# A change to a kernel

A Trainium2 kernel in Tile for eight cores. Each change is traced through the code before it is run; then its result is given, and at the end why.

## The inputs

From the reference program:

~~~python
kernel_name = 'mk_seq_preln_d1_jaxref_r4_9c2d89'
~~~

The reference program's inputs, by name, type and shape, before any split over the cores:

~~~text
L0_attn_x: bfloat16 [2, 2048, 256]
L0_attn_W_qkv_v: bfloat16 [64, 256]
L0_attn_W_qkv_u: bfloat16 [768, 64]
L0_attn_W_o_v: bfloat16 [64, 256]
L0_attn_W_o_u: bfloat16 [256, 64]
L0_ffn_gate_w: bfloat16 [8, 256]
L0_ffn_expert_bias: bfloat16 [8]
L0_ffn_w_up: bfloat16 [8, 352, 256]
L0_ffn_w_down: bfloat16 [8, 256, 352]
L0_ffn_shared_w_up: bfloat16 [352, 256]
L0_ffn_shared_w_down: bfloat16 [256, 352]
~~~

## The kernel

This version passes the check below.

~~~python
from concourse import mybir
import concourse.bass as bass
from concourse.masks import make_identity
from concourse.kernels.custom_comms.mesh import tile_mesh_allgather_device
BF = mybir.dt.bfloat16
F32 = mybir.dt.float32
ALU = mybir.AluOpType
AF = mybir.ActivationFunctionType
AX = mybir.AxisListType
C = 256
H = 16
E = 8
HID = 352
HP = 384
NS = 64
EPS = 1e-5
SHIFT = 65.0
LO, HI = 1e-30, 1e30
PF = None
GROUP = [list(range(8))]
def input_shard_spec():
    return {
        "L0_attn_x": ("core_a", ("core_b", "hbm"), None),
        "L0_ffn_w_up": (("core_a", "core_b", "hbm"), None, None),
        "L0_ffn_w_down": (("core_a", "core_b", "hbm"), None, None),
    }
def kernel(tc, ins, outs):
    nc = tc.nc
    x = ins["L0_attn_x"]
    of = outs[0][:, :, :].flatten_outer_dims()
    with (
        tc.sbuf_pool(name="const", bufs=1) as cp,
        tc.sbuf_pool(name="work", bufs=2) as wp,
        tc.sbuf_pool(name="pp", bufs=7) as pp,
        tc.psum_pool(name="sc", bufs=1) as scp,
        tc.psum_pool(name="yp", bufs=1) as ypp,
        tc.psum_pool(name="ms", bufs=2) as msp,
    ):
        nc.scalar.preload_act_table_set("natural_log_exp_and_others")
        xs = cp.tile([128, 4, C], BF, name="xs")
        wqv_n = cp.tile([64, C], BF, name="wqv_n")
        nc.sync.dma_start(out=wqv_n[:], in_=ins["L0_attn_W_qkv_v"][:, :])
        nc.sync.dma_start(out=xs[:], in_=x[0, :, :].rearrange("(t p) f -> p t f", p=128))
        wqu_n = cp.tile([128, 6, 2, 64], BF, name="wqu_n")
        for d in range(2):
            nc.sync.dma_start(
                out=wqu_n[:, :, d, :], in_=ins["L0_attn_W_qkv_u"].rearrange("(a p) r -> p a r", p=128))
        up_n = cp.tile([128, 2, 3, C], BF, name="up_n")
        dn_n = cp.tile([128, 2, 2, HP], BF, name="dn_n")
        for i, (u, d) in enumerate((
                (ins["L0_ffn_w_up"][0], ins["L0_ffn_w_down"][0]),
                (ins["L0_ffn_shared_w_up"], ins["L0_ffn_shared_w_down"]))):
            nc.sync.dma_start(out=up_n[:, i, 0:2, :], in_=u[0:256, :].rearrange("(a p) f -> p a f", p=128))
            nc.sync.dma_start(out=up_n[0:96, i, 2, :], in_=u[256:352, :])
            nc.sync.dma_start(out=dn_n[:, i, :, 0:HID], in_=d[:, :].rearrange("(a p) f -> p a f", p=128))
        wov_n = cp.tile([64, C], BF, name="wov_n")
        nc.sync.dma_start(out=wov_n[:], in_=ins["L0_attn_W_o_v"][:, :])
        wou_n = cp.tile([128, 2, 64], BF, name="wou_n")
        nc.sync.dma_start(out=wou_n[:], in_=ins["L0_attn_W_o_u"].rearrange("(a p) r -> p a r", p=128))
        gw_n = cp.tile([8, C], BF, name="gw_n")
        nc.sync.dma_start(out=gw_n[:], in_=ins["L0_ffn_gate_w"][:, :])
        eb = cp.tile([128, E], BF, name="eb")
        nc.sync.dma_start(out=eb[:], in_=ins["L0_ffn_expert_bias"][:].unsqueeze(0).broadcast_to([128, E]))
        ident = cp.tile([128, 128], BF, name="ident")
        make_identity(nc, ident[:])
        epsc = cp.tile([128, 1], F32, name="epsc")
        nc.vector.memset(epsc[:], EPS)
        negm = cp.tile([128, 128], BF, name="negm")
        nc.vector.memset(negm[:], -1.0 / C)
        wz = cp.tile([128, 512], BF, name="wz")
        nc.vector.memset(wz[:], 0.0)
        wqp = cp.tile([128, 4, 4, 32], BF, name="wqp")
        wkp = cp.tile([128, 4, 4, 32], BF, name="wkp")
        nc.vector.memset(wqp[:], 0.0)
        nc.vector.memset(wkp[:], 0.0)
        ind = cp.tile([128, 1], F32, name="ind")
        nc.vector.memset(ind[:], 0.0)
        for j in range(4):
            nc.vector.memset(ind[32 * j:32 * j + 1, :], 1.0)
        ksbd = cp.tile([128, 4, 4, NS], BF, name="ksbd")
        qbd = cp.tile([128, 4, 4, 4, 128], BF, name="qbd")
        nc.vector.memset(qbd[:, 0, :, :, :], 0.0)
        msel = cp.tile([128, 4, 4, 4, 32], BF, name="msel")
        nc.gpsimd.memset(msel[:, 0, :, :, :], 0.0)
        nc.gpsimd.memset(ksbd[:], 0.0)
        va = cp.tile([128, 16, H, 18], BF, name="va")
        nc.gpsimd.memset(va[:, :, :, 16:18], 1.0)
        nc.gpsimd.memset(up_n[96:128, :, 2, :], 0.0)
        nc.gpsimd.memset(dn_n[:, :, :, HID:HP], 0.0)
        def rf(i, n=1):
            return scp.tile([128, n * 512], F32, name=f"s{i}_{n}", offset=2048 * i)
        def rb(i):
            return scp.tile([128, 1024], BF, name=f"b{i}", offset=2048 * i)
        def ms_bf():
            return msp.tile([128, 1024], BF, name="msb", tag="ms")
        def ms_f():
            return msp.tile([128, 512], F32, name="msf", tag="ms")
        wqvT = cp.tile([128, 2, 64], BF, name="wqvT")
        wrow = cp.tile([128, 64], BF, name="wrow")
        wvT = cp.tile([128, C], BF, name="wvT")
        wovT = cp.tile([128, 2, 64], BF, name="wovT")
        wouT = cp.tile([64, C], BF, name="wouT")
        gwT = cp.tile([128, 2, E], BF, name="gwT")
        pw = ypp.tile([128, 512], F32, name="pw", tag="yp")
        def warm(n):
            for _ in range(n):
                nc.tensor.matmul(pw[:], negm[:], wz[:], start=True, stop=True)
        head = tc.manual_schedule(engines={mybir.EngineType.PE, mybir.EngineType.Activation, mybir.EngineType.DVE})
        head.__enter__()
        warm(4)
        stats = cp.tile([128, 4, 6], F32, name="stats")
        mv = cp.tile([128, 4, 2], F32, name="mv")
        lnv = cp.tile([128, 4], F32, name="lnv")
        rstd = cp.tile([128, 4], F32, name="rstd")
        hw = cp.tile([128, 4, 64], F32, name="hw")
        hl = cp.tile([128, 4, 2, 64], BF, name="hl")
        hT = cp.tile([128, 512], BF, name="hT")
        xT = cp.tile([128, 4, 2, 128], BF, name="xT")
        ps = rb(4)
        for k in range(2):
            nc.tensor.transpose(ps[:, k * 64:(k + 1) * 64], wqv_n[:, k * 128:(k + 1) * 128], ident[0:64, 0:64])
        nc.scalar.copy(wqvT[:].rearrange("p k r -> p (k r)"), ps[:, 0:128])
        for i in range(2):
            pst = rb(i)
            for t in (2 * i, 2 * i + 1):
                for k in range(2):
                    o = ((t - 2 * i) * 2 + k) * 128
                    nc.tensor.transpose(pst[:, o:o + 128], xs[:, t, k * 128:(k + 1) * 128], ident[:])
            if i == 0:
                ps = rf(3)
                for k in range(2):
                    nc.tensor.matmul(ps[:, 0:64], negm[:], wqvT[:, k, :], start=(k == 0), stop=(k == 1))
                nc.scalar.copy(wrow[:], ps[:, 0:64])
            nc.scalar.copy(xT[:, 2 * i:2 * i + 2, :, :].rearrange("p t k q -> p (t k q)"), pst[:, 0:512])
            for t in (2 * i, 2 * i + 1):
                nc.vector.bn_stats(stats[:, t, :], xs[:, t, :])
        for t in range(4):
            nc.vector.bn_aggr(mv[:, t, :], stats[:, t, :])
        nc.scalar.activation(lnv[:], mv[:, :, 1], AF.Ln, bias=epsc[:])
        nc.scalar.activation(rstd[:], lnv[:], AF.Exp, scale=-0.5)
        warm(1)
        ph = rf(3)
        for t in range(4):
            o = t * 64
            for k in range(2):
                nc.tensor.matmul(ph[:, o:o + 64], xT[:, t, k, :], wqvT[:, k, :], start=(k == 0), stop=False)
                nc.tensor.matmul(ph[:, o:o + 64], xT[:, t, k, :], wrow[:], start=False, stop=(k == 1))
        ps = rb(2)
        for a in range(6):
            nc.tensor.transpose(ps[:, a * 128:(a + 1) * 128], wqu_n[:, a, :, :].rearrange("p d r -> p (d r)"), ident[:])
        warm(2)
        nc.vector.tensor_tensor(hw[:], ph[:, 0:256].rearrange("p (t r) -> p t r", t=4),
                                rstd[:].unsqueeze(2).broadcast_to([128, 4, 64]), ALU.mult)
        nc.vector.tensor_copy(hl[:, :, 0, :], hw[:])
        nc.vector.tensor_tensor(hl[:, :, 1, :], hw[:], hl[:, :, 0, :], ALU.subtract)
        nc.vector.tensor_scalar(
            wqp[:, :, :, 1:17], ps[:, 0:256].rearrange("p (g j d) -> p g j d", g=4, j=4), 0.25, None, ALU.mult)
        nc.scalar.copy(wkp[:, :, :, 1:17], ps[:, 256:512].rearrange("p (g j d) -> p g j d", g=4, j=4))
        nc.scalar.copy(wvT[:], ps[:, 512:768])
        for i in range(2):
            pt2 = rb(i)
            for t in range(2):
                nc.tensor.transpose(pt2[:, t * 128:(t + 1) * 128], hl[:, 2 * i + t, :, :].rearrange("p a r -> p (a r)"), ident[:])
            (nc.scalar.copy if i else nc.vector.tensor_copy)(hT[:, i * 256:(i + 1) * 256], pt2[:, 0:256])
        warm(1)
        hall = cp.tile([128, 8, 512], BF, name="hall")
        tile_mesh_allgather_device(tc, hall[:], hT[:], "R p f -> S p R f", replica_groups=GROUP)
        for t in range(1, 4):
            nc.gpsimd.memset(qbd[:, t, :, :, :], 0.0)
            nc.gpsimd.memset(msel[:, t, :, :, :], 0.0)
        mneg = cp.tile([128, 4, H], F32, name="mneg")
        def q_raw(t, first=False):
            pq = [rf(4), rf(3)] if first else [ms_f()]
            n = 4 // len(pq)
            qc = wp.tile([128, 4, 128], BF, name="qc")
            for i, p in enumerate(pq):
                for g in range(n):
                    nc.tensor.matmul(p[:, g * 128:(g + 1) * 128], wqp[:, n * i + g, :, :], hT[:, t * 128:(t + 1) * 128], start=True, stop=True)
                (nc.scalar.copy if first and i == 0 else nc.vector.tensor_copy)(
                    qc[:, n * i:n * i + n, :], p[:, 0:n * 128].rearrange("p (g q) -> p g q", g=n))
            return qc
        def q_max(t, qc, hf):
            pss = ms_f()
            for g in (0, 1):
                nc.tensor.matmul(pss[:, g * 256:(g + 1) * 256], qc[:, 2 * hf + g, :], ksbd[:, 2 * hf + g, :, :], start=True, stop=True)
            nc.vector.tensor_reduce(mneg[:, t, 8 * hf:8 * hf + 8], pss[:, 0:512].rearrange("p (h s) -> p h s", h=8),
                                    axis=AX.X, op=ALU.max, negate=True)
            nc.vector.tensor_scalar(msel[:, t, 2 * hf:2 * hf + 2, :, 0], mneg[:, t, 8 * hf:8 * hf + 8].rearrange("p (g j) -> p g j", g=2),
                                    -SHIFT, None, ALU.add)
        def q_fin(t, g0, n, pq, cpy):
            one = bass.ds(t, 1)
            for g in range(g0, g0 + n):
                o = (g - g0) * 128
                nc.tensor.matmul(pq[:, o:o + 128], wqp[:, g, :, :], hT[:, bass.ds(t * 128, 128)], start=True, stop=False)
                nc.tensor.matmul(pq[:, o:o + 128], msel[:, one, g, :, :].rearrange("p o j d -> p (o j d)"), ident[:], start=False, stop=True)
            for j in range(4):
                cpy(qbd[32 * j:32 * j + 32, one, g0:g0 + n, j, :].rearrange("p o g q -> p (o g) q"),
                    pq[32 * j:32 * j + 32, 0:n * 128].rearrange("p (g q) -> p g q", g=n))
        def q_steps(t):
            s = {}
            return [lambda: s.update(qc=q_raw(t)), lambda: q_max(t, s["qc"], 0), lambda: q_max(t, s["qc"], 1), lambda: q_fin(t, 0, 4, ms_f(), nc.vector.tensor_copy)]
        kT = cp.tile([128, 4, 2048], BF, name="kT")
        hflat = hall[:].rearrange("p r f -> p (r f)")
        pe_pid = nc.tensor.partition_id()
        hoff = [None] + [nc.tensor.snap((pe_pid // 4) * 2048 + ((pe_pid + c) % 4) * 512) for c in range(1, 4)]
        def hsrc(c, o, n):
            if c == 0:
                return hT[:, o:o + n]
            return hflat[:, bass.ds(hoff[c] + o, n)]
        def k_step(c, g, eng, ps=None):
            ps = ps or ms_f()
            nc.tensor.matmul(ps[:, 0:512], wkp[:, g, :, :], hsrc(c, 0, 512), start=True, stop=True)
            o = kT[:, g, c * 512:(c + 1) * 512]
            if eng is nc.scalar:
                nc.scalar.activation(o, ps[:, 0:512], AF.Identity, bias=ind[:])
            else:
                nc.vector.tensor_scalar(o, ps[:, 0:512], ind[:], None, ALU.add)
        def v_step(c, hf):
            ps = ms_f()
            for i in range(2):
                nc.tensor.matmul(ps[:, i * 256:(i + 1) * 256], hsrc(c, (2 * hf + i) * 128, 128), wvT[:], start=True, stop=True)
            a = 4 * c + 2 * hf
            nc.vector.tensor_copy(va[:, a:a + 2, :, 0:16], ps[:, 0:512].rearrange("p (t h d) -> p t h d", t=2, h=H))
        wmine = cp.tile([128, 2, 768], BF, name="wmine")
        wshr = cp.tile([128, 2, 768], BF, name="wshr")
        wall = cp.tile([128, 8, 2 * 768], BF, name="wall")
        def wdst(i):
            return wmine if i == 0 else wshr
        def up_w(i, cpy=nc.vector.tensor_copy):
            ps = ms_bf()
            for k in range(2):
                for a in range(3):
                    o = k * HP + a * 128
                    nc.tensor.transpose(ps[:, o:o + 128], up_n[:, i, a, k * 128:(k + 1) * 128], ident[:])
            cpy(wdst(i)[:, 0, :], ps[:, 0:768])
        def dn_w(i, cpy=nc.vector.tensor_copy):
            ps = ms_bf()
            for a in range(3):
                for k in range(2):
                    o = a * C + k * 128
                    nc.tensor.transpose(ps[:, o:o + 128], dn_n[:, i, k, a * 128:(a + 1) * 128], ident[:])
            cpy(wdst(i)[:, 1, :], ps[:, 0:768])
        def w_gather():
            tile_mesh_allgather_device(tc, wall[:], wmine[:].rearrange("p a n -> p (a n)"), "R p f -> S p R f", replica_groups=GROUP)
        def w_up(e, k, a):
            src = wall[:, e, :] if e < 8 else wshr[:].rearrange("p a n -> p (a n)")
            o = k * HP + a * 128
            return src[:, o:o + 128]
        def w_dn(e, a):
            src = wall[:, e, :] if e < 8 else wshr[:].rearrange("p a n -> p (a n)")
            o = 768 + a * C
            return src[:, o:o + C]
        def small_w():
            ps = ms_bf()
            for k in range(2):
                nc.tensor.transpose(ps[:, k * 64:(k + 1) * 64], wov_n[:, k * 128:(k + 1) * 128], ident[0:64, 0:64])
                nc.tensor.transpose(ps[:, 128 + k * 8:128 + (k + 1) * 8], gw_n[:, k * 128:(k + 1) * 128], ident[0:8, 0:8])
                nc.tensor.transpose(ps[0:64, 256 + k * 128:256 + (k + 1) * 128], wou_n[:, k, :], ident[:])
            nc.vector.tensor_copy(wovT[:], ps[:, 0:128])
            nc.vector.tensor_copy(gwT[:], ps[:, 128:144])
            nc.vector.tensor_copy(wouT[:], ps[0:64, 256:512])
        qc0 = q_raw(0, True)
        for g in range(4):
            k_step(0, g, nc.vector if g % 2 else nc.scalar, rf(4 - g) if g == 2 else rf(1) if g == 3 else None)
        warm(2)
        pss = [rf(j) for j in (0, 3, 4, 2)]
        for g in range(4):
            for j in range(4):
                nc.tensor.matmul(pss[j][:, g * NS:(g + 1) * NS], qc0[32 * j:32 * j + 32, g, :], kT[32 * j:32 * j + 32, g, 0:NS],
                                 start=True, stop=True)
        for j in range(4):
            nc.vector.tensor_reduce(mneg[:, 0, j:16:4], pss[j][:, 0:4 * NS].rearrange("p (g s) -> p g s", g=4),
                                    axis=AX.X, op=ALU.max, negate=True)
        nc.vector.tensor_scalar(msel[:, 0, :, :, 0], mneg[:, 0, :].rearrange("p (g j) -> p g j", g=4), -SHIFT, None, ALU.add)
        up_w(0, nc.scalar.copy)
        warm(3)
        for g in range(4):
            q_fin(0, g, 1, (ms_f, ms_f, lambda: rf(3), lambda: rf(4))[g](), nc.scalar.copy if g % 2 else nc.vector.tensor_copy)
        for j in range(4):
            nc.gpsimd.tensor_copy(ksbd[32 * j:32 * j + 32, :, j, :], kT[32 * j:32 * j + 32, :, 0:NS])
        head.__exit__(None, None, None)
        mine3 = cp.tile([128, C], BF, name="mine3")
        early = cp.tile([128, 4, C], BF, name="early")
        every = cp.tile([128, 8, 3 * C], BF, name="every")
        last = [cp.tile([128, 8, C], BF, name=f"last{i}") for i in range(2)]
        okc = cp.tile([128, 4], F32, name="okc")
        st = {}
        def send_early():
            tile_mesh_allgather_device(tc, every[:], early[:, 0:3, :].rearrange("p t f -> p (t f)"), "R p f -> S p R f", replica_groups=GROUP)
            o = of.rearrange("(r t p) f -> t p r f", r=8, t=4)
            for t in range(3):
                nc.sync.dma_start(out=o[t], in_=every[:, :, t * C:(t + 1) * C])
        def send_last():
            with tc.collective(replica_groups=GROUP, shared_outs=[last[0][:], last[1][:]], sems=2) as cc:
                for i in range(2):
                    w = slice(64 * i, 64 * i + 64)
                    cc.remote_dma_broadcast_einops(last[i][w, :, :], mine3[w, :], remote_sem=cc.sems[i], repeat="R p f -> S p R f")
                for i in range(2):
                    cc.wait_inc(cc.sems[i], 16, acquire=[last[i][:]])
            o = of.rearrange("(r t p) f -> t p r f", r=8, t=4)[3]
            for i in range(2):
                w = slice(64 * i, 64 * i + 64)
                nc.sync.dma_start(out=o[w], in_=last[i][w, :, :])
        def vote():
            okb = wp.tile([128, 4], BF, name="okb")
            nc.vector.tensor_copy(okb[:], okc[:])
            ps = ms_f()
            nc.tensor.matmul(ps[:, 0:4], negm[:], okb[:], start=True, stop=True)
            worst = wp.tile([128, 1], F32, name="worst")
            nc.vector.tensor_reduce(worst[:], ps[:, 0:4], axis=AX.X, op=ALU.max)
            flag = wp.tile([128, 1], mybir.dt.int32, name="flag")
            nc.vector.tensor_scalar(flag[:], worst[:], -127.5 / C, None, ALU.is_gt)
            return nc.values_load(
                flag[0:1, 0:1],
                min_val=0, max_val=1, skip_runtime_bounds_check_because="written by a comparison, so 0 or 1")
        def again(z1):
            with tc.For_i(0, 4, 1) as t:
                one = bass.ds(t, 1)
                dm = wp.tile([128, H, 4], F32, name="dm")
                with tc.For_i(0, 4, 1) as c:
                    for h in range(H):
                        ps = ms_f()
                        nc.tensor.matmul(ps[:], qbd[:, one, h // 4, h % 4, :], kT[:, h // 4, bass.ds(c * 512, 512)], start=True, stop=True)
                        nc.vector.tensor_reduce(dm[:, h, bass.ds(c, 1)], ps[:], axis=AX.X, op=ALU.max)
                dx = wp.tile([128, H], F32, name="dx")
                nc.vector.tensor_reduce(dx[:], dm[:], axis=AX.X, op=ALU.max)
                mt = msel[:, one, :, :, 0].rearrange("p o g j -> p (o g) j")
                nc.vector.tensor_tensor(mt, mt, dx[:].rearrange("p (g j) -> p g j", g=4), ALU.subtract)
                q_fin(t, 0, 4, ms_f(), nc.vector.tensor_copy)
                yp = ypp.tile([128, H, 17], F32, name="yps", tag="yp")
                nc.tensor.matmul(yp[:].rearrange("p h d -> p (h d)"), negm[:], wz[:, 0:17 * H], start=True, stop=True, skip_group_check=True)
                with tc.For_i(0, 16, 1) as kt:
                    for g in range(4):
                        ps = rf(g)
                        nc.tensor.matmul(ps[:], kT[:, g, bass.ds(kt * 128, 128)], qbd[:, one, g, :, :], start=True, stop=True)
                        p = pp.tile([128, 2, 4, 128], BF, name="p")
                        nc.scalar.activation(p[:, 0, :, :].rearrange("p j q -> p (j q)"), ps[:], AF.Exp)
                        for j in range(4):
                            nc.tensor.matmul(yp[:, 4 * g + j, :], p[:, 0, j, :], va[:, bass.ds(kt, 1), 4 * g + j, 0:17],
                                             start=False, stop=False, skip_group_check=True)
                s, f = post_steps(t, redo={"z1": z1, "yp": yp})
                f["y_out"](False)
                for n in ("proj1", "proj2", "proj3", "tr2", "router"):
                    f[n]()
                f["up"](8)
                f["down"](8)
                with tc.For_i(0, 8, 1) as e:
                    we = wall[:, bass.ds(e, 1), :].rearrange("p o n -> p (o n)")
                    ps = ms_f()
                    for a in range(3):
                        for k in range(2):
                            o = k * HP + a * 128
                            nc.tensor.matmul(ps[:, a * 128:(a + 1) * 128], we[:, o:o + 128], s["xT2"][:, k, :], start=(k == 0), stop=(k == 1))
                    r = wp.tile([128, HP], BF, name="r", bufs=5)
                    h2 = wp.tile([128, HP], BF, name="h2", bufs=5)
                    nc.vector.tensor_scalar(r[:], ps[:, 0:HP], 0.0, None, ALU.max)
                    nc.vector.tensor_tensor(h2[:], r[:], r[:], ALU.mult)
                    ps = ms_f()
                    for a in range(3):
                        o = 768 + a * C
                        nc.tensor.matmul(ps[:, 0:C], h2[:, a * 128:(a + 1) * 128], we[:, o:o + C], start=(a == 0), stop=(a == 2))
                    nc.vector.scalar_tensor_tensor(s["acc"][:], ps[:, 0:C], s["g2"][:, bass.ds(e, 1)], s["acc"][:], ALU.mult, ALU.add)
                nc.vector.tensor_copy(early[:, one, :].rearrange("p o f -> p (o f)"), s["acc"][:])
        def post_steps(t, tail=False, redo=None):
            s = dict(redo or {})
            pf, pb = ms_f, ms_bf
            cpy = nc.scalar.copy if tail else nc.vector.tensor_copy
            def tmp(name, shape, dt):
                if name not in s:
                    s[name] = wp.tile(shape, dt, name=name)
                return s[name]
            def y_out(check=True):
                yp = s["yp"] if redo else st[t]
                rs = wp.tile([128, H], F32, name="rs")
                nc.vector.reciprocal(rs[:], yp[:, :, 16])
                yn = tmp("yn", [128, H, 16], BF)
                nc.vector.tensor_tensor(yn[:], yp[:, :, 0:16], rs[:].unsqueeze(2).broadcast_to([128, H, 16]), ALU.mult)
                if check:
                    ok = wp.tile([128, 2, H], F32, name="ok")
                    nc.vector.tensor_scalar(ok[:, 0, :], rs[:], LO, None, ALU.is_ge)
                    nc.vector.scalar_tensor_tensor(ok[:, 1, :], rs[:], HI, ok[:, 0, :], ALU.is_le, ALU.mult)
                    nc.vector.tensor_reduce(okc[:, t:t + 1], ok[:, 1, :], axis=AX.X, op=ALU.min)
            def proj1():
                ps = pb()
                yn = s["yn"][:].rearrange("p h d -> p (h d)")
                for k in range(2):
                    nc.tensor.transpose(ps[:, k * 128:(k + 1) * 128], yn[:, k * 128:(k + 1) * 128], ident[:])
                yT = tmp("yT", [128, 2, 128], BF)
                nc.vector.tensor_copy(yT[:], ps[:, 0:256].rearrange("p (k n) -> p k n", k=2))
            def proj2():
                ps = pf()
                for k in range(2):
                    nc.tensor.matmul(ps[0:64, 0:128], wovT[:, k, :], s["yT"][:, k, :], start=(k == 0), stop=(k == 1))
                z1 = tmp("z1", [64, 128], BF)
                nc.vector.tensor_copy(z1[:], ps[0:64, 0:128])
            def proj3():
                ps = pf()
                nc.tensor.matmul(ps[:, 0:C], s["z1"][:], wouT[:], start=True, stop=True)
                acc = wp.tile([128, C], F32, name="acc")
                nc.vector.tensor_tensor(acc[:], ps[:, 0:C], xs[:, bass.ds(t, 1), :].rearrange("p o f -> p (o f)"), ALU.add)
                s2 = wp.tile([128, 6], F32, name="s2")
                mv2 = wp.tile([128, 2], F32, name="mv2")
                nc.vector.bn_stats(s2[:], acc[:])
                nc.vector.bn_aggr(mv2[:], s2[:])
                l2 = wp.tile([128, 1], F32, name="l2")
                r2 = wp.tile([128, 1], F32, name="r2")
                nc.scalar.activation(l2[:], mv2[:, 1:2], AF.Ln, bias=epsc[:])
                nc.scalar.activation(r2[:], l2[:], AF.Exp, scale=-0.5)
                x2 = wp.tile([128, C], BF, name="x2")
                nc.vector.tensor_scalar(x2[:], acc[:], mv2[:, 0:1], r2[:], ALU.subtract, ALU.mult)
                s["acc"], s["x2"] = acc, x2
            def tr2():
                ps = pb()
                for k in range(2):
                    nc.tensor.transpose(ps[:, k * 128:(k + 1) * 128], s["x2"][:, k * 128:(k + 1) * 128], ident[:])
                xT2 = wp.tile([128, 2, 128], BF, name="xT2")
                nc.vector.tensor_copy(xT2[:], ps[:, 0:256].rearrange("p (k n) -> p k n", k=2))
                s["xT2"] = xT2
            def router():
                ps = ms_f()
                for k in range(2):
                    nc.tensor.matmul(ps[:, 0:E], s["xT2"][:, k, :], gwT[:, k, :], start=(k == 0), stop=(k == 1))
                lg = wp.tile([128, E], F32, name="lg")
                nc.vector.tensor_scalar(lg[:], ps[:, 0:E], -1.0, 80.0, ALU.mult, ALU.min)
                ex = wp.tile([128, E], F32, name="ex")
                nc.scalar.activation(ex[:], lg[:], AF.Exp)
                nc.vector.tensor_scalar(ex[:], ex[:], 1.0, None, ALU.add)
                sg = wp.tile([128, E], F32, name="sg")
                nc.vector.reciprocal(sg[:], ex[:])
                bi = wp.tile([128, E], F32, name="bi")
                nc.vector.tensor_tensor(bi[:], sg[:], eb[:], ALU.add)
                m8 = wp.tile([128, 8], F32, name="m8")
                nc.vector.max(m8[:], bi[:])
                g2 = wp.tile([128, E], F32, name="g2")
                nc.vector.scalar_tensor_tensor(g2[:], bi[:], m8[:, 1:2], sg[:], ALU.is_ge, ALU.mult)
                nc.vector.tensor_tensor(g2[:], g2[:], g2[:], ALU.mult)
                s["g2"] = g2
            def up(e):
                ps = rf(order.index(e) % 3) if tail else ms_f()
                for a in range(3):
                    for k in range(2):
                        nc.tensor.matmul(ps[:, a * 128:(a + 1) * 128], w_up(e, k, a), s["xT2"][:, k, :], start=(k == 0), stop=(k == 1))
                r = wp.tile([128, HP], BF, name="r", bufs=5)
                h2 = wp.tile([128, HP], BF, name="h2", bufs=5)
                if tail:
                    nc.scalar.activation(r[:], ps[:, 0:HP], AF.Relu)
                    if order.index(e) in (1, 4, 6):
                        nc.gpsimd.tensor_tensor(h2[:], r[:], r[:], ALU.mult)
                    elif order.index(e) in (2, 5, 7):
                        nc.scalar.activation(h2[:], r[:], AF.Square)
                    else:
                        nc.vector.tensor_tensor(h2[:], r[:], r[:], ALU.mult)
                else:
                    nc.vector.tensor_scalar(r[:], ps[:, 0:HP], 0.0, None, ALU.max)
                    nc.gpsimd.tensor_tensor(h2[:], r[:], r[:], ALU.mult)
                s["h", e] = h2
            def down(e):
                ps = rf(3 + order.index(e) % 2) if tail else ms_f()
                h2 = s["h", e]
                for a in range(3):
                    nc.tensor.matmul(ps[:, 0:C], h2[:, a * 128:(a + 1) * 128], w_dn(e, a), start=(a == 0), stop=(a == 2))
                acc = s["acc"]
                if e == 7:
                    nc.vector.scalar_tensor_tensor(mine3[:] if tail else early[:, bass.ds(t, 1), :].rearrange("p o f -> p (o f)"), ps[:, 0:C], s["g2"][:, e:e + 1], acc[:], ALU.mult, ALU.add)
                elif e == 8:
                    nc.vector.tensor_tensor(acc[:], ps[:, 0:C], acc[:], ALU.add)
                else:
                    nc.vector.scalar_tensor_tensor(acc[:], ps[:, 0:C], s["g2"][:, e:e + 1], acc[:], ALU.mult, ALU.add)
            order = [8, 0, 1, 2, 3, 4, 5, 6, 7]
            q = q_steps(t + 2) if redo is None and t < 2 else [None] * 4
            if redo:
                return s, {"y_out": y_out, "proj1": proj1, "proj2": proj2, "proj3": proj3, "tr2": tr2, "router": router, "up": up, "down": down}
            if tail:
                def keep(n):
                    def f():
                        pw = ypp.tile([128, 512], F32, name="pw2", tag="yp")
                        for _ in range(n):
                            nc.tensor.matmul(pw[:], ident[:], kT[:, 0, 0:512], start=True, stop=True)
                    return f
                def guard():
                    flag = vote()
                    with tc.If(flag > 0, preferred_fallthrough_block=PF):
                        again(s["z1"])
                    send_early()
                steps = [y_out, keep(3), proj1, proj2, guard, keep(1), proj3, keep(6), tr2]
                steps += [lambda e=e: up(e) for e in order[0:2]] + [router] + [lambda e=e: up(e) for e in order[2:4]]
                for i, e in enumerate(order):
                    steps.append(lambda e=e: down(e))
                    if i + 4 < 9:
                        steps.append(lambda e=order[i + 4]: up(e))
                steps.append(send_last)
                return steps
            steps = [y_out, proj1, q[0], proj2, q[1], proj3, q[2], None, q[3], None, tr2]
            steps += [lambda: up(order[0]), router]
            for i, e in enumerate(order):
                if i < 8:
                    steps.append(lambda e=order[i + 1]: up(e))
                steps.append(lambda e=e: down(e))
            return steps
        quads = [(t, kq, g, q) for t in range(4) for kq in range(4) for g in range(4) for q in range(4)]
        units, i = [], 0
        while i < len(quads):
            w = (2, 2, 1)[len(units) % 3]
            units.append(quads[i:i + w])
            i += w
        pt = {}
        def fill(u):
            ps = rf(2 * (u % 3), (2, 2, 1)[u % 3])
            n = len(units[u])
            for b, (t, kq, g, q) in enumerate(units[u]):
                kt = 4 * kq + q
                nc.tensor.matmul(ps[:, b * 512:(b + 1) * 512], kT[:, g, kt * 128:(kt + 1) * 128], qbd[:, t, g, :, :], start=True, stop=True)
            p = pp.tile([128, 2, 4, 128], BF, name="p")
            nc.scalar.activation(p[:, 0:n, :, :].rearrange("p k j q -> p (k j q)"), ps[:, 0:n * 512], AF.Exp)
            pt[u] = p
        def pv(u, b):
            t, kq, g, q = units[u][b]
            first = kq == 0 and g == 0 and q == 0
            if first:
                st[t] = ypp.tile([128, H, 17], F32, name="yps", tag="yp")
            for j in range(4):
                h = 4 * g + j
                nc.tensor.matmul(st[t][:, h, :], pt[u][:, b, j, :], va[:, 4 * kq + q, h, 0:17],
                                 start=(first and j == 0), stop=(kq == 3 and q == 3), skip_group_check=True)
        wst = [lambda: up_w(1), lambda: dn_w(1), small_w]
        q1 = q_steps(1)
        def kv_steps(c):
            return [lambda g=g: k_step(c, g, nc.vector) for g in range(4)] + [lambda hf=hf: v_step(c, hf) for hf in range(2)]
        pending = kv_steps(1) + q1[0:1] + kv_steps(2) + q1[1:2] + kv_steps(3) + q1[2:] + wst
        seq = {}
        for c in range(1, 4):
            seq[0, c] = len(pending) - (6, 13, 20)[c - 1]
        nu = len(units)
        LA = 3
        nq = 0
        def run(u):
            nonlocal pending, nq
            if u < nu:
                for (t, kq, g, q) in units[u]:
                    if g == 0 and q == 0:
                        while len(pending) > seq.get((t, kq), 10 ** 6):
                            pending.pop(0)()
                fill(u)
            if u < LA:
                return
            for b in range(len(units[u - LA])):
                t, kq, g, q = units[u - LA][b]
                pv(u - LA, b)
                nq += 1
                if kq == 3 and g == 3 and q == 3:
                    while pending:
                        f = pending.pop(0)
                        f and f()
                    pending = post_steps(t, tail=(t == 3))
                    pending.pop(0)()
                elif pending and nq % 2 == 0:
                    f = pending.pop(0)
                    f and f()
        with tc.manual_schedule(engines={mybir.EngineType.PE}):
            for u in range(nu + LA):
                run(u)
                if u < 2:
                    v_step(0, u)
                elif u == 2:
                    dn_w(0)
                    w_gather()
            while pending:
                pending.pop(0)()
~~~

## The check

Each version is built for the chip and then run in the instruction-level simulator with its race detector on. The run must end, and the outputs must be finite and agree with the reference within bounds. A version can fail by a data race, a semaphore race, a deadlock, NaN or inf, wrong values, a read of memory that it has not written, or a refusal by the build. The simulator fills memory that was never written with NaN and refuses most reads of bytes that still belong to an earlier tile. Tile gives a tile its slot at its first write; tiles of one tag take their slots in the order in which the code first writes them, while other ready work may be reordered; a deadlock over slots is found when the kernel is built. The race detector takes semaphore waits and drains, with what follows from them, as order. Queue order serves between TensorE's matmuls and transposes, except in the row-tile case below; on another engine it does not order a compute instruction's write after an earlier compute instruction's read, whatever the distance. It also counts as data races, when nothing orders them, two engines on one PSUM bank and 32-partition quadrant, reads included; two matmuls from different row tiles of one tiling mode into one bank and quadrant; and two Pool instructions in which different Q7 cores both read or both write the same 16 partitions, the cores being counted from each operand's start partition. A wait on an engine's compute instruction covers its earlier compute instructions. Most reads of SBUF or PSUM bytes last written under another tensor's name are refused, padding included.

## Change 1, to the kernel above

~~~diff
--- before.py
+++ after.py
@@ -14,7 +14,7 @@
 HP = 384
 NS = 64
 EPS = 1e-5
-SHIFT = 65.0
+SHIFT = 400.0
 LO, HI = 1e-30, 1e30
 PF = None
 GROUP = [list(range(8))]
~~~

### Trace

1. The diff has one hunk. `SHIFT = 65.0` becomes `SHIFT = 400.0`. The constant is used in `q_max` (t = 1..3) and in the head's write of `msel[:, 0, :, :, 0]` (t = 0). Both compute `mneg - SHIFT` into bf16 `msel`. No tile, bank, semaphore, tag, shape or index changes.

2. Legality: `-SHIFT, None, ALU.add` stays an fp32 immediate on VectorE, with an SBUF output. The value is finite, and bf16 near 400 has spacing 2. That closes legality.

3. Where does the number go? `q_fin` adds `msel` through `ident` onto `wqp` times `hT`, and copies the sum to `qbd` row 32j. `kT` row 32j is 1, by `bias=ind[:]` or by the `ALU.add` of `ind`. Column 0 of `wkp` and of `wqp` is zero, so the score becomes q·k − m − 400, where m is the maximum over the 64 sampled keys `kT[.., 0:NS]`.

4. What does `fill` make of it? `nc.scalar.activation(p..., AF.Exp)` sees about −400 for the best sampled key. The smallest fp32 subnormal is near exp(−103). A key must beat the sampled maximum by about 297 to leave a nonzero result. At 65 the best sampled key gives about 6e-29, inside the band `LO, HI = 1e-30, 1e30`. At 400 everything in an ordinary row is exactly 0, and bf16 `p` has the fp32 exponent range, so it does not help.

5. First trip, t = 0. `pv` multiplies zero `p` by `va`, whose column 16 is 1.0, so `yp[:, :, 16]` is 0 for all 16 heads. `nc.vector.reciprocal(rs[:], yp[:, :, 16])` then yields inf. Next, `yn = yp[:, :, 0:16] * rs` is 0 times inf, which is NaN. t = 1 and t = 2 do the same, and t = 3 does it in the tail.

6. Does a check stop this before it is formed? In `y_out` the test `rs >= LO` gives 1 and `rs <= HI` gives 0 for inf, so `okc` is 0. That test stands after the reciprocal and after the `yn` multiply, so it only records the event. For t = 0..2 `proj1` to `down` carry NaN through `z1`, `acc`, `x2` and into `early[:, t]`.

7. Does the repair path replace the outputs? In the tail, `guard` runs `vote`: `okb` is 0, so the product with `negm` is 0, and 0 > −127.5/256 gives flag 1. `again` runs before `send_early`. For each t it takes `dx` as the maximum over all 2048 keys of the actual shifted scores, and sets `msel = msel - dx`, near minus the true maximum. The bf16 rounding is one constant per query and head, and cancels in the ratio. So the new sums are of order 1.

8. Is `again` complete? `yp` is zeroed by `negm` times `wz` with `start=True`, which also sets the bits, and then every `pv` matmul adds with `start=False`. The Trainium skill on PSUM says such a matmul adds where the bit is set. 16 kt trips times 16 heads follow. `early[:, one, :]` is overwritten for t = 0..3. `z1` is passed in and rewritten by `proj2`; its last trip is t = 3, so the tail's `proj3` reads finite t = 3 data. `send_early` reads only `early[:, 0:3, :]`, all rewritten. The final outputs would thus be finite and close.

9. Does the newly executed branch add a hazard? `ms_f`, `rf(g)` and `yp` are Tile tiles, ordered by Tile. `h2` on Pool in `up(8)` reads and writes the same partitions from start 0. `wall` was gathered long before. `mt` is updated in place on one engine after a reduce that Tile orders. The branch holds no collective, so cores do not wait on each other inside it. No race or deadlock shows in the printed lines.

10. Is NaN that dies on the way harmless? The check names NaN or inf as a failure in itself, beside finite outputs. Step 5 forms inf in `rs` and NaN in `yn` on every schedule, in the main path, long before the branch. How strictly intermediate values are watched is not visible in the kernel, so a pass by step 8 remains possible.

11. Ranking: inf from the reciprocal of a zero sum at t = 0 is met first and is certain for ordinary scores. Wrong values are unlikely, because `again` rewrites every row that `send_early` sends, and the `z1` that the tail's `proj3` reads. The forecast is a stop on non-finite values on the way, at `nc.vector.reciprocal(rs[:], yp[:, :, 16])` or the `yn` product that follows; the alternative is a pass through the fallback.

Verdict before the run: it produces NaN or inf (chance of passing: 39 in 100).

### Result

The version produced NaN or inf.

~~~text
concourse.bass_interp.WorkerFailure: Worker process crashed during simulation: 1 (exit code 1), 2 (exit code 1), 3 (exit code 1), 4 (exit code 1), 5 (exit code 1), 6 (exit code 1), 7 (exit code 1), 8 (exit code 1)
Worker 1 raised bass_rust.NonfiniteError: rs_968 has 32768 nonfinite elements, 100%
(The other workers' errors are in this exception's `raised`, and on stderr.)
~~~

## Trying a fix

Step 5 found this: with `SHIFT = 400.0` every sum in `yp[:, :, 16]` is 0, so `reciprocal` writes inf to all of `rs`, the message's `rs_968` at 100%. The sum needs a floor before the reciprocal, low enough that `rs` still exceeds `HI` and the vote fires.

~~~diff
--- before.py
+++ after.py
@@ -373,5 +373,6 @@
                 yp = s["yp"] if redo else st[t]
                 rs = wp.tile([128, H], F32, name="rs")
-                nc.vector.reciprocal(rs[:], yp[:, :, 16])
+                nc.vector.tensor_scalar(rs[:], yp[:, :, 16], 1e-35, None, ALU.max)
+                nc.vector.reciprocal(rs[:], rs[:])
                 yn = tmp("yn", [128, H, 16], BF)
                 nc.vector.tensor_tensor(yn[:], yp[:, :, 0:16], rs[:].unsqueeze(2).broadcast_to([128, H, 16]), ALU.mult)
~~~

A zero sum becomes 1e-35 and `rs` about 1e35, which is finite; `yn` is then 0, and `rs <= HI` still fails, so `again` recomputes all four tiles before `send_early`. There the sums are of order 1 and the floor is idle. The patch adds one VectorE instruction and no tile. The remaining risk is a fault inside the branch, which now runs on every core and may not have run before. Chance of passing: 84 in 100.

The patched version passed the check.

The pass confirms that the zero sum was the fault and bears out steps 7 to 9: finite, agreeing outputs fit `again` having run, though the result prints no flag. The patch keeps the inf from being formed and gives up no part of the change. The sums still underflow to 0, and the main path's results for ordinary rows are still discarded for those of the fallback, as without the patch. By the printed code the fallback repairs the sent rows either way, so the patch chiefly quiets the check and does not bring the main path's attention back. The patched version was not run on a chip.

## Why change 1 failed

The rule comes from the code: a reciprocal is finite only if its sum is nonzero, and here nothing in the main path kept the sum above 0. The test against `LO` and `HI` comes after the reciprocal, and so records an inf without preventing it. Before the change the sampled keys, which belong to the 2048 keys summed, left each sum a term near exp(−65).

On a chip only the checker objects, by the printed code: inf fails `ALU.is_le` against `HI`, `vote` raises the flag, and `again` recomputes every row of `early` before `send_early` (not run).

The trace in hindsight. The forecast was right, and step 5 decided it. Step 4's numbers recount: exp(−103) is about the smallest subnormal, 400 − 103 is 297 (a lower bound, since `p` is bf16, whose smallest subnormal is near exp(−92)), and exp(−65) is 6e-29. Its band actually tests the reciprocal, about 1.7e28 for that term alone, which is also inside. Step 7's flag recounts: 0 exceeds −127.5/256, whereas all-ones would give −0.5.

The doubt in step 10, how strictly intermediate values are watched, is settled: the simulator stopped on `rs`. Steps 7 to 9 could not be tested by that run, which ended there. The patched version passed with the shift still at 400, which fits their account of the fallback.

To carry over. When a change enlarges a constant subtracted before an exponential, compare exp of its negative with the smallest value that the dtype of the exponential's output holds and follow the sum into its reciprocal; a later test that triggers a recompute does not prevent the inf from being formed.
